# A change to a kernel

A Trainium2 kernel in Tile for eight cores. Each change is traced through the code before it is run; then its result is given, and at the end why.

## The inputs

From the reference program:

~~~python
kernel_name = 'mk_seq_postln_d1_jaxref_r8_7fd003'
~~~

The reference program's inputs, by name, type and shape, before any split over the cores:

~~~text
L0_attn_x: bfloat16 [8, 256, 128]
L0_ffn_wqkv: bfloat16 [2, 128, 1536]
L0_ffn_q_scale: bfloat16 [2, 64]
L0_ffn_k_scale: bfloat16 [2, 64]
L0_ffn_wo: bfloat16 [2, 512, 128]
L0_ffn_ln_g: bfloat16 [2, 128]
L0_ffn_ln_b: bfloat16 [2, 128]
L0_ffn_w1: bfloat16 [2, 128, 682]
L0_ffn_b1: bfloat16 [2, 682]
L0_ffn_w2: bfloat16 [2, 341, 128]
L0_ffn_b2: bfloat16 [2, 128]
~~~

## The kernel

This version passes the check below.

~~~python
import math
from contextlib import ExitStack
import ml_dtypes
import numpy as np
import concourse.bass as bass
from concourse import mybir
F32 = mybir.dt.float32
BF = mybir.dt.bfloat16
ALU = mybir.AluOpType
ACT = mybir.ActivationFunctionType
AX = mybir.AxisListType
NEG = -1.0e30
LN_EPS = 1e-5
SS_SCALE = float(2.0**20)
R_BACK = float(2.0**10)
R_CLIP = 1e12 / R_BACK
LN_EXP_SET = "natural_log_exp_and_others"
GELU_SET = "gelu_and_others"
CT1 = 136
def input_shard_spec():
    return {"L0_attn_x": (("core_a", "core_b", "hbm"), None, None)}
def _consts():
    p = np.arange(128)
    ident = np.eye(128, dtype=np.float32)
    m0 = np.where((p[None, :] <= p[:, None]) & (p[:, None] - p[None, :] <= 64), 0.0, NEG)
    m1 = np.full((128, 128), NEG)
    for q in range(64):
        for c in range(64):
            if c <= q:
                m1[q, c] = 0.0
                m1[64 + q, 64 + c] = 0.0
            if c >= q:
                m1[q, 64 + c] = 0.0
                m1[64 + q, c] = 0.0
    cen = ident - 1.0 / 128.0
    ones_mean = np.full((128, 128), 1.0 / 128.0)
    mask4 = np.zeros((128, 4))
    mask4[p, (p // 8) % 4] = 1.0
    ind = np.zeros((128, 2))
    ind[:64, 0] = 1.0
    ind[64:, 1] = 1.0
    one = np.ones((128, 2))
    itop, ibot = ident.copy(), ident.copy()
    itop[64:] = 0.0
    ibot[:64] = 0.0
    pack = [ident, mask4, ind, one, m0, m0.T, m1, m1.T, cen, ones_mean, itop, ibot]
    names = ["ident", "mask4", "ind", "one", "m0", "mt0", "m1", "mt1", "cen", "mean", "itop", "ibot"]
    offs, o = {}, 0
    for n, a in zip(names, pack):
        offs[n] = (o, a.shape[1])
        o += a.shape[1]
    arr = np.concatenate(pack, axis=1).astype(ml_dtypes.bfloat16)
    n = 256
    dh = 64
    half = np.arange(0, dh, 2, dtype=np.float64)
    inv = 1.0 / 10000.0 ** (half / dh)
    t = np.arange(n, dtype=np.float64)
    fr = t[:, None] * inv[None, :]
    base = (half + 0.4 * dh) / (1.4 * dh)
    sc = base[None, :] ** ((t - n // 2) / 32.0)[:, None]
    cos, sin = np.cos(fr), np.sin(fr)
    tab = np.zeros((2, 128, 2, 2, 64))
    for s, f in ((0, sc * 8.0), (1, 1.0 / sc)):
        f = f * R_BACK
        c2 = np.concatenate([cos * f, cos * f], axis=1)
        s2 = np.concatenate([sin * f, -sin * f], axis=1)
        tab[:, :, 0, s, :] = c2.reshape(2, 128, 64)
        tab[:, :, 1, s, :] = s2.reshape(2, 128, 64)
    tab = tab.transpose(1, 0, 2, 3, 4).reshape(128, 512).astype(np.float32)
    return arr, offs, tab
def kernel(tc, ins, outs):
    nc = tc.nc
    E = mybir.EngineType
    with ExitStack() as st:
        sb = st.enter_context(tc.tile_pool(name="sb", bufs=1))
        wk = st.enter_context(tc.tile_pool(name="wk", bufs=2))
        ps = st.enter_context(tc.tile_pool(name="ps", bufs=8, space=bass.MemoryType.PSUM))
        st.enter_context(tc.manual_schedule(engines={E.PE, E.Activation, E.DVE, E.Pool, E.SP}))
        _body(tc, nc, sb, wk, ps, ins, outs)
def _body(tc, nc, sb, wk, ps, ins, outs):
    x_in = ins["L0_attn_x"]
    wqkv_in, wo_in = ins["L0_ffn_wqkv"], ins["L0_ffn_wo"]
    w1_in, w2_in = ins["L0_ffn_w1"], ins["L0_ffn_w2"]
    carr, offs, tabarr = _consts()
    cdram = nc.inline_tensor(carr, name="consts_bf")
    tdram = nc.inline_tensor(tabarr, name="rope_tab")
    def bank(shape, dt=F32):
        return ps.tile(shape, dt, name="bank")
    V, S, G, T = nc.vector, nc.scalar, nc.gpsimd, nc.tensor
    mm = T.matmul
    acc = dict(start=False, stop=True, skip_group_check=True)
    ct1 = sb.tile([128, CT1], BF, name="ct1")
    ct2 = sb.tile([128, carr.shape[1] - CT1], BF, name="ct2")
    xt = sb.tile([128, 2, 128], BF, name="xt")
    nc.scalar.dma_start(out=ct1[:], in_=cdram[:, 0:CT1])
    nc.sync.dma_start(out=xt[:], in_=x_in[0].rearrange("(p two) d -> p two d", two=2))
    S.preload_act_table_set(LN_EXP_SET)
    def C(n):
        o, w = offs[n]
        return ct1[:, o : o + w] if o < CT1 else ct2[:, o - CT1 : o - CT1 + w]
    ident = C("ident")
    W, WO, W1, W2 = [], [], [], []
    for l in range(2):
        W.append(sb.tile([128, 3, 8, 64], BF, name=f"wqkv{l}"))
        WO.append(sb.tile([128, 4, 128], BF, name=f"wo{l}"))
        W1.append(sb.tile([128, 2, 384], BF, name=f"w1_{l}"))
        W2.append(sb.tile([128, 3, 128], BF, name=f"w2_{l}"))
    tabf = sb.tile([128, 512], F32, name="tabf")
    qsk = sb.tile([128, 2, 2, 64], BF, name="qsk")
    lnr = sb.tile([4, 128], BF, name="lnr")
    b1r = sb.tile([1, 2, 2, 384], BF, name="b1r")
    b2r = sb.tile([2, 2, 128], BF, name="b2r")
    b2f = sb.tile([1, 128], BF, name="b2f")
    onesz = sb.tile([2, 257], BF, name="onesz")
    xv = sb.tile([128, 16, 9], BF, name="xv")
    H = [sb.tile([128, 257], BF, name=f"h{l}") for l in range(2)]
    OT = [sb.tile([128, 4, 257], BF, name=f"ot{l}") for l in range(2)]
    U = [sb.tile([128, 3, 257], BF, name=f"u{l}") for l in range(2)]
    epst = sb.tile([128, 1], F32, name="epst")
    V.memset(epst[:], LN_EPS)
    mhalf = sb.tile([128, 1], F32, name="mhalf")
    V.memset(mhalf[:], -0.5)
    G.memset(xv[:], 1.0)
    G.memset(onesz[:], 1.0)
    G.memset(onesz[:, 0:1], 0.0)
    G.memset(onesz[0:1, 0:1], 1.0)
    G.memset(b2r[:], 0.0)
    G.memset(H[0][:, 0:1], 0.0)
    G.memset(H[0][0:64, 256:257], 0.0)
    G.memset(b1r[:, :, :, 341:384], 0.0)
    for l in range(2):
        G.memset(W1[l][:, :, 341:384], 0.0)
        G.memset(W2[l][:, 2, :], 0.0)
        G.memset(OT[l][:, :, 0:1], 0.0)
        G.memset(U[l][:, :, 0:1], 0.0)
    nc.sync.dma_start(out=tabf[:], in_=tdram[:, :])
    for s, nm in ((0, "L0_ffn_q_scale"), (1, "L0_ffn_k_scale")):
        nc.sync.dma_start(out=qsk[:, :, s, :], in_=ins[nm][:, :].unsqueeze(0).to_broadcast([128, 2, 64]))
    nc.sync.dma_start(out=W[0][:].rearrange("p s h d -> p (s h d)"), in_=wqkv_in[0])
    nc.sync.dma_start(out=ct2[:], in_=cdram[:, CT1:])
    for l in range(2):
        if l:
            nc.sync.dma_start(out=W[l][:].rearrange("p s h d -> p (s h d)"), in_=wqkv_in[l])
        for g in range(2):
            nc.sync.dma_start(
                out=WO[l][64 * g : 64 * g + 64, :, :],
                in_=wo_in[l, 256 * g : 256 * g + 256, :].rearrange("(i d) m -> d i m", d=64),
            )
        nc.sync.dma_start(out=W1[l][:, :, 0:341], in_=w1_in[l].rearrange("p (s c) -> p s c", s=2))
        if not l:
            nc.sync.dma_start(out=lnr[0:2, :], in_=ins["L0_ffn_ln_g"][:, :])
            nc.sync.dma_start(out=lnr[2:4, :], in_=ins["L0_ffn_ln_b"][:, :])
            nc.sync.dma_start(
                out=b1r[:, :, :, 0:341], in_=ins["L0_ffn_b1"][:, :].rearrange("l (s c) -> l s c", s=2).unsqueeze(0)
            )
            for f in range(2):
                fs = slice(64 * f, 64 * f + 64)
                nc.sync.dma_start(out=b2r[f : f + 1, :, fs], in_=ins["L0_ffn_b2"][:, fs].unsqueeze(0))
            nc.sync.dma_start(out=b2f[:], in_=ins["L0_ffn_b2"][1:2, :])
        nc.sync.dma_start(out=W2[l][:, 0:2, :], in_=w2_in[l, 0:256, :].rearrange("(c p) m -> p c m", p=128))
        nc.sync.dma_start(out=W2[l][0:85, 2, :], in_=w2_in[l, 256:341, :])
    def ln_tok(src_ap, out_ap, tag):
        stt = wk.tile([128, 6], F32, name="bst_" + tag)
        V.bn_stats(stt[:], src_ap)
        mv = wk.tile([128, 2], F32, name="bmv_" + tag)
        V.bn_aggr(mv[:], stt[:])
        r = wk.tile([128, 1], F32, name="rs_" + tag)
        if tag == "z":
            ve = wk.tile([128, 1], F32, name="ve_" + tag)
            G.tensor_tensor(ve[:], mv[:, 1:2], epst[:], op=ALU.add)
            G.tensor_tensor(r[:], ve[:], mhalf[:], op=ALU.pow)
        else:
            lv = wk.tile([128, 1], F32, name="lv_" + tag)
            S.activation(lv[:], mv[:, 1:2], ACT.Ln, bias=epst[:])
            S.activation(r[:], lv[:], ACT.Exp, scale=-0.5)
        V.tensor_scalar(out_ap, src_ap, mv[:, 0:1], r[:], op0=ALU.subtract, op1=ALU.mult)
    RS = [None, None]
    def prep_rs(l):
        rs = sb.tile([128, 8], F32, name=f"wors{l}")
        V.tensor_reduce(rs[:], WO[l][:].rearrange("p i (f m) -> p (i f) m", f=2), axis=AX.X, op=ALU.add)
        V.tensor_scalar(rs[:], rs[:], -1.0 / 128.0, None, op0=ALU.mult)
        RS[l] = rs
    x0 = sb.tile([128, 2, 128], BF, name="x0")
    xTs = sb.tile([128, 128], BF, name="xTs")
    xm4 = sb.tile([128, 4, 128], BF, name="xm4")
    pxT = [bank([128, 128]), bank([128, 128])]
    for b in pxT:
        mm(b[:], xt[:, 0, :], ident, start=True, stop=True)
    S.activation(xTs[:], pxT[0][:], ACT.Copy)
    V.tensor_tensor(
        xm4[:],
        pxT[1][:].unsqueeze(1).to_broadcast([128, 4, 128]),
        C("mask4").unsqueeze(2).to_broadcast([128, 4, 128]),
        op=ALU.mult,
    )
    S.activation(xv[:, :, 0:8], xt[:, 0, :].rearrange("p (h e) -> p h e", h=16), ACT.Copy)
    sc0 = 1.0 / math.sqrt(8.0)
    negm0 = sb.tile([128, 16], BF, name="negm0")
    P0 = sb.tile([128, 16, 64], BF, name="P0")
    sbk = []
    for rg in range(4):
        b = bank([128, 4, 64])
        sbk.append(b)
        r = slice(32 * rg, 32 * rg + 32)
        for sg in range(2):
            c = slice(64 * sg, 64 * sg + 64)
            mm(b[c, :, :], xTs[r, c], xm4[r, :, c], start=True, stop=True, tile_position=(32 * rg, 64 * sg))
    po = bank([128, 16, 9])
    for rg in range(4):
        V.tensor_reduce(negm0[:, 4 * rg : 4 * rg + 4], sbk[rg][:], axis=AX.X, op=ALU.max, negate=True)
    def s0_max(rg):
        for sg in range(2):
            c = slice(64 * sg, 64 * sg + 64)
            for j in range(4):
                k = 4 * rg + j
                mm(sbk[rg][c, j, :], negm0[c, k : k + 1].to_broadcast([64, 64]), ident[c, c], **acc)
        S.activation(P0[:, 4 * rg : 4 * rg + 4, :], sbk[rg][:], ACT.Exp, scale=sc0)
    def s0_pv(rg):
        for h in range(4 * rg, 4 * rg + 4):
            for sg in range(2):
                c = slice(64 * sg, 64 * sg + 64)
                mm(po[c, h, :], P0[c, h, :], xv[c, h, :], start=True, stop=True)
    s0_max(0)
    s0_max(1)
    for rg in range(4):
        if rg + 2 < 4:
            s0_max(rg + 2)
        s0_pv(rg)
    ln_tok(xt[:, 1, :], x0[:, 1, :], "a")
    prep_rs(0)
    rd0 = sb.tile([128, 16], F32, name="rd0")
    V.reciprocal(rd0[:], po[:, :, 8])
    a0 = sb.tile([128, 16, 8], F32, name="a0")
    V.tensor_tensor(a0[:], po[:, :, 0:8], rd0[:].unsqueeze(2).to_broadcast([128, 16, 8]), op=ALU.mult)
    r0 = sb.tile([128, 128], F32, name="r0")
    V.tensor_tensor(r0[:], a0[:].rearrange("p h e -> p (h e)"), xt[:, 0, :], op=ALU.add)
    ln_tok(r0[:], x0[:, 0, :], "b")
    pT0 = [bank([128, 2, 128]), bank([128, 2, 128])]
    for b in pT0:
        for par in (1, 0):
            mm(b[:, par, :], x0[:, par, :], ident, start=True, stop=True)
    pv = [b[:].rearrange("p r i -> p i r") for b in pT0]
    S.activation(H[0][0:64, 0:256].rearrange("p (i r) -> p i r", r=2), pv[0][0:64], ACT.Copy)
    V.tensor_copy(H[0][64:128, 1:257].rearrange("p (i r) -> p i r", r=2), pv[1][64:128])
    lnc = sb.tile([128, 4], F32, name="lnc")
    lbc = sb.tile([128, 2], BF, name="lbc")
    tab, WOC, B1C = [None] * 2, [None] * 2, [None] * 2
    def prep_tab(l):
        tb = sb.tile([128, 2, 2, 8, 64], BF, name=f"tab{l}")
        tab[l] = tb
        for t in range(2):
            for ab in range(2):
                o = 128 * (2 * t + ab)
                G.tensor_tensor(
                    tb[:, t, ab].rearrange("p (i s) d -> p i (s d)", s=2),
                    tabf[:, o : o + 128].unsqueeze(1).to_broadcast([128, 4, 128]),
                    qsk[:, l, :, :].rearrange("p s d -> p (s d)").unsqueeze(1).to_broadcast([128, 4, 128]),
                    op=ALU.mult,
                )
    def prep_ln():
        plc = bank([128, 4])
        mm(plc[:], lnr[:], ident[0:4, 0:4], start=True, stop=True)
        V.tensor_copy(lnc[:], plc[:])
        V.tensor_copy(lbc[:], plc[:, 2:4])
    def prep_wo(l):
        woc = sb.tile([128, 4, 2, 128], BF, name=f"woc{l}")
        rsv = RS[l][:].rearrange("p (i f) -> p i f", f=2)
        for f in range(2):
            same = slice(64 * f, 64 * f + 64)
            other = slice(64 - 64 * f, 128 - 64 * f)
            sbc = rsv[:, :, f : f + 1].to_broadcast([128, 4, 64])
            G.tensor_tensor(woc[:, :, f, same], WO[l][:, :, same], sbc, op=ALU.add)
            G.tensor_copy(woc[:, :, f, other], sbc)
        WOC[l] = woc
    def prep_bias(l):
        pb = bank([128, 6])
        for s in range(2):
            for c in range(3):
                k = 3 * s + c
                cs = slice(128 * c, 128 * c + 128)
                mm(pb[:, k : k + 1], b1r[0:1, l, s, cs], onesz[0:1, 1:2], start=(k == 0), stop=True, skip_group_check=True)
                mm(pb[:, k : k + 1], W1[l][:, s, cs], lbc[:, l : l + 1], **acc)
        b1c = sb.tile([128, 6], BF, name=f"b1c{l}")
        V.tensor_copy(b1c[:], pb[:])
        B1C[l] = b1c
    QK, VT = {}, {}
    def attention(l, t):
        Hl, Wl, tb = H[l], W[l], tab[l]
        c0 = 128 * t
        hT = Hl[:, c0 : c0 + 128]
        AB = wk.tile([128, 2, 4, 2, 2, 64], BF, name="AB")
        sqs, pqks = [], []
        for g in range(2):
            pqT = bank([128, 4, 128])
            for c in range(4):
                s, h = c % 2, 4 * g + 2 * (c // 2)
                mm(pqT[:, c, :], Wl[:, s, h : h + 2, :].rearrange("p h d -> p (h d)"), hT, start=True, stop=True)
            sq = wk.tile([128, 4, 128], BF, name=f"sq{g}")
            S.activation(sq[:], pqT[:], ACT.Square)
            sqs.append(sq)
        yield
        pss = bank([128, 16])
        for g in range(2):
            pqk = bank([128, 8, 64])
            mm(
                pqk[:].rearrange("p (h s) d -> p h s d", s=2),
                hT,
                Wl[:, 0:2, 4 * g : 4 * g + 4, :].rearrange("p s h d -> p h s d"),
                start=True,
                stop=True,
            )
            for c in range(4):
                k = 8 * g + 4 * (c // 2) + c % 2
                mm(pss[:, k : k + 3 : 2], sqs[g][:, c, :], C("ind"), start=True, stop=True)
            lns = wk.tile([128, 8], F32, name="lns")
            S.activation(lns[:], pss[:, 8 * g : 8 * g + 8], ACT.Ln, scale=SS_SCALE)
            rr = wk.tile([128, 8], F32, name="rr")
            S.activation(rr[:], lns[:], ACT.Exp, scale=-0.5)
            qn = wk.tile([128, 8, 64], BF, name="qn")
            V.scalar_tensor_tensor(
                qn[:], rr[:].unsqueeze(2).to_broadcast([128, 8, 64]), R_CLIP, pqk[:], op0=ALU.min, op1=ALU.mult
            )
            A = AB[:, 0, :, :, g, :].rearrange("p i s d -> p (i s) d")
            B = AB[:, 1, :, :, g, :].rearrange("p i s (f e) -> p (i s) f e", f=2)
            V.tensor_tensor(A, qn[:], tb[:, t, 0], op=ALU.mult)
            for f in range(2):
                es, eo = slice(32 * f, 32 * f + 32), 1 - f
                V.tensor_tensor(B[:, :, eo, :], qn[:, :, es], tb[:, t, 1, :, es], op=ALU.mult)
            yield
        pvv = bank([128, 512])
        mm(pvv[:], hT, Wl[:, 2, :, :], start=True, stop=True)
        v = wk.tile([128, 8, 64], BF, name=f"v{t}")
        S.activation(v[:].rearrange("p h d -> p (h d)"), pvv[:], ACT.Copy)
        VT[t] = v
        if t == 1:
            pvm = bank([128, 512])
            mm(pvm[0:64, :], Hl[:, 128:192], Wl[:, 2, :, :], start=True, stop=True)
            mm(pvm[64:128, :], Hl[:, 64:128], Wl[:, 2, :, :], start=True, stop=True)
            vm = wk.tile([128, 8, 64], BF, name="vmix")
            S.activation(vm[:].rearrange("p h d -> p (h d)"), pvm[:], ACT.Copy)
        yield
        qk = wk.tile([128, 4, 2, 128], BF, name=f"qk{t}")
        QK[t] = qk
        for hf in range(2):
            pr = bank([128, 2, 2, 128])
            for ii in range(2):
                i = 2 * hf + ii
                for s in range(2):
                    mm(pr[:, ii, s, :], AB[:, 0, i, s].rearrange("p g d -> p (g d)"), ident, start=True, stop=False)
                    mm(pr[:, ii, s, :], AB[:, 1, i, s].rearrange("p g d -> p (g d)"), ident, start=False, stop=True)
            S.activation(qk[:, 2 * hf : 2 * hf + 2, :, :], pr[:], ACT.Copy)
        yield
        k0 = QK[0]
        mS, mT = (C("m0"), C("mt0")) if t == 0 else (C("m1"), C("mt1"))
        negm = wk.tile([128, 8], BF, name="negm")
        pSs = []
        for g in range(2):
            pS = bank([128, 4, 128])
            mm(pS[:], ident, mS.unsqueeze(1).to_broadcast([128, 4, 128]), start=True, stop=True)
            pSs.append(pS)
        grs = [slice(0, 64), slice(64, 128)]
        for i in range(4):
            for g, gr in enumerate(grs):
                mm(pSs[g][:, i, 0:64], qk[gr, i, 0, :], qk[gr, i, 1, 0:64], **acc)
            for g, gr in enumerate(grs):
                if t == 1:
                    mm(pSs[g][0:64, i, 64:128], qk[gr, i, 0, 0:64], k0[gr, i, 1, 64:128], **acc)
                mm(pSs[g][64:128, i, 64:128], qk[gr, i, 0, 64:128], qk[gr, i, 1, 64:128], **acc)
        for g in range(2):
            pS = pSs[g]
            V.tensor_reduce(negm[:, 4 * g : 4 * g + 4], pS[:], axis=AX.X, op=ALU.max, negate=True)
        pSTs = []
        for g in range(2):
            pST = bank([128, 4, 128])
            mm(pST[:], ident, mT.unsqueeze(1).to_broadcast([128, 4, 128]), start=True, stop=True)
            pSTs.append(pST)
        for i in range(4):
            if t == 0:
                for g, gr in enumerate(grs):
                    mm(pSTs[g][0:64, i, :], qk[gr, i, 1, 0:64], qk[gr, i, 0, :], **acc)
                    mm(pSTs[g][64:128, i, 64:128], qk[gr, i, 1, 64:128], qk[gr, i, 0, 64:128], **acc)
            else:
                for g, gr in enumerate(grs):
                    mm(pSTs[g][0:64, i, :], qk[gr, i, 1, 0:64], qk[gr, i, 0, :], **acc)
                    mm(pSTs[g][64:128, i, 0:64], k0[gr, i, 1, 64:128], qk[gr, i, 0, 0:64], **acc)
                for g, gr in enumerate(grs):
                    mm(pSTs[g][64:128, i, 64:128], qk[gr, i, 1, 64:128], qk[gr, i, 0, 64:128], **acc)
        yield
        PT = []
        for g in range(2):
            for i in range(4):
                k = 4 * g + i
                mm(pSTs[g][:, i, :], negm[:, k : k + 1].to_broadcast([128, 128]), ident, **acc)
            pt = wk.tile([128, 4, 128], BF, name=f"pt{g}")
            S.activation(pt[:], pSTs[g][:], ACT.Exp)
            PT.append(pt)
        yield
        pd = bank([128, 8])
        pn = bank([128, 4, 128])
        for g in range(2):
            for i in range(4):
                mm(pd[:, 4 * g + i : 4 * g + i + 1], PT[g][:, i, :], C("one")[:, 0:1], start=True, stop=True)
        for i in range(4):
            for g, gr in enumerate(grs):
                h = 4 * g + i
                if t == 0:
                    mm(pn[gr, i, :], v[:, h, :], PT[g][:, i, :], start=True, stop=True)
                else:
                    mm(pn[gr, i, 0:64], vm[:, h, :], PT[g][:, i, 0:64], start=True, stop=True)
            if t == 1:
                for g, gr in enumerate(grs):
                    h = 4 * g + i
                    mm(pn[gr, i, 64:128], v[:, h, :], PT[g][:, i, 64:128], start=True, stop=True)
        rd = wk.tile([128, 8], BF, name="rd")
        with nc.allow_low_precision(reason="softmax denominators multiply bf16 values"):
            V.reciprocal(rd[:], pd[:])
        nsb = wk.tile([128, 4, 128], BF, name="nsb")
        S.activation(nsb[:], pn[:], ACT.Copy)
        pR = bank([128, 4, 128])
        for i in range(4):
            for g in range(2):
                k = 4 * g + i
                mm(pR[64 * g : 64 * g + 64, i, :], rd[:, k : k + 1].to_broadcast([128, 64]), ident, start=True, stop=True)
        V.tensor_tensor(OT[l][:, :, 1 + c0 : 129 + c0], nsb[:], pR[:], op=ALU.mult)
        yield
    PGA = {}
    def ffn_a(l, t):
        c0 = 128 * t
        ph = bank([128, 128])
        mm(ph[:], C("cen"), H[l][:, c0 : c0 + 128], start=True, stop=False)
        for f in range(2):
            o = c0 + 1 - f
            for i in range(4):
                mm(ph[:], WOC[l][:, i, f, :], OT[l][:, i, o : o + 128], start=False, stop=(f == 1 and i == 3))
        sq = wk.tile([128, 128], BF, name="hsq")
        S.activation(sq[:], ph[:], ACT.Square)
        pvr = bank([128, 128])
        mm(pvr[:], C("mean"), sq[:], start=True, stop=True)
        pg = bank([128, 3, 128])
        pa = bank([128, 3, 128])
        for pp, s in ((pg, 1), (pa, 0)):
            mm(pp[:], ident, B1C[l][:, 3 * s : 3 * s + 3].unsqueeze(2).to_broadcast([128, 3, 128]), start=True, stop=True)
        PGA[t] = pg, pa
        lv = wk.tile([128, 128], F32, name="hlv")
        S.activation(lv[:], pvr[:], ACT.Ln, bias=epst[:])
        r = wk.tile([128, 128], F32, name="hrs")
        S.activation(r[:], lv[:], ACT.Exp, scale=-0.5)
        hn = wk.tile([128, 128], BF, name="hn")
        V.scalar_tensor_tensor(hn[:], ph[:], lnc[:, l : l + 1], r[:], op0=ALU.mult, op1=ALU.mult)
        yield
        for pp, s in ((pg, 1), (pa, 0)):
            for c in range(3):
                mm(pp[:, c, :], W1[l][:, s, 128 * c : 128 * c + 128], hn[:], **acc)
        gl = wk.tile([128, 3, 128], BF, name="gl")
        S.activation(gl[:], pg[:], ACT.Gelu)
        V.tensor_tensor(U[l][:, :, 1 + c0 : 129 + c0], pa[:], gl[:], op=ALU.mult)
    def next_a(l, t):
        c0 = 128 * t
        n = 128 + t
        ph = bank([128, 129])
        mm(ph[:, 0:n], ident, H[l][:, c0 : c0 + n], start=True, stop=True)
        mm(ph[:, 0:n], b2r[:, l, :], onesz[:, c0 : c0 + n], **acc)
        for i in range(4):
            for f in range(2):
                rows = slice(64 * f, 64 * f + 64)
                o = c0 + 1 - f
                m = 128 + t * f
                mm(ph[rows, 0:m], WO[l][:, i, rows], OT[l][:, i, o : o + m], **acc)
        return ph
    def next_b(l, t, ph):
        c0 = 128 * t
        n = 128 + t
        for c in range(3):
            for f in range(2):
                rows = slice(64 * f, 64 * f + 64)
                o = c0 + 1 - f
                m = 128 + t * f
                mm(ph[rows, 0:m], W2[l][:, c, rows], U[l][:, c, o : o + m], **acc)
        V.tensor_copy(H[l + 1][:, c0 : c0 + n], ph[:, 0:n])
    mine = sb.tile([128, 2, 128], BF, name="mine")
    def final_a(t):
        c = slice(1 + 128 * t, 129 + 128 * t)
        pz = bank([128, 128])
        mm(pz[:], onesz[0:1, 1:129], b2f[:], start=True, stop=True)
        for hh in H:
            mm(pz[:], hh[:, 128 * t : 128 * t + 128], C("itop"), **acc)
            mm(pz[:], hh[:, c], C("ibot"), **acc)
        for i in range(4):
            mm(pz[:], OT[1][:, i, c], WO[1][:, i, :], **acc)
        return pz
    def final_b(t, pz):
        c = slice(1 + 128 * t, 129 + 128 * t)
        for k in range(3):
            mm(pz[:], U[1][:, k, c], W2[1][:, k, :], **acc)
        ln_tok(pz[:], mine[:, t, :], "z")
    prep_tab(0)
    prep_ln()
    prep_wo(0)
    for l in range(2):
        ga = [attention(l, 0), attention(l, 1)]
        fa = [ffn_a(l, 0), ffn_a(l, 1)]
        for t in (0, 0, 0, 1, 0, 1, 0, 1, 0, 1, 0, 1):
            next(ga[t])
        if l == 0:
            prep_rs(1)
            prep_bias(0)
            prep_tab(1)
            prep_wo(1)
        for t in (0, 1, 1):
            next(ga[t])
        next(fa[0])
        next(ga[1])
        next(fa[1])
        S.preload_act_table_set(GELU_SET)
        nx = [next_a(l, t) if l == 0 else final_a(t) for t in range(2)]
        for t in range(2):
            next(fa[t], None)
        if l == 0:
            S.preload_act_table_set(LN_EXP_SET)
            for t in range(2):
                next_b(l, t, nx[t])
            prep_bias(1)
        else:
            for t in range(2):
                final_b(t, nx[t])
    every = sb.tile([128, 8, 2, 128], BF, name="every")
    with tc.collective(replica_groups=[list(range(8))], shared_outs=[every[:]], sems=1) as cc:
        (recv,) = cc.sems
        cc.remote_dma_broadcast_einops(
            every[:].rearrange("p r t d -> p r (t d)"),
            mine[:].rearrange("p t d -> p (t d)"),
            remote_sem=recv,
            repeat="R p f -> S p R f",
        )
        cc.wait_inc(recv, 16, acquire=[every[:]])
    o = outs[0]
    for t in range(2):
        eng = nc.sync if t == 0 else nc.scalar
        eng.dma_start(
            out=o[:, 128 * t : 128 * t + 128, :].rearrange("r p d -> p r d"),
            in_=every[:, :, t, :],
        )
~~~

## The check

Each version is built for the chip and then run in the instruction-level simulator with its race detector on. The run must end, and the outputs must be finite and agree with the reference within bounds. A version can fail by a data race, a semaphore race, a deadlock, NaN or inf, wrong values, a read of memory that it has not written, or a refusal by the build. The simulator fills memory that was never written with NaN and refuses most reads of bytes that still belong to an earlier tile. Tile gives a tile its slot at its first write; tiles of one tag take their slots in the order in which the code first writes them, while other ready work may be reordered; a deadlock over slots is found when the kernel is built.

## Change 1, to the kernel above

~~~diff
--- before.py
+++ after.py
@@ -76,8 +76,10 @@
         wk = st.enter_context(tc.tile_pool(name="wk", bufs=2))
         ps = st.enter_context(tc.tile_pool(name="ps", bufs=8, space=bass.MemoryType.PSUM))
         st.enter_context(tc.manual_schedule(engines={E.PE, E.Activation, E.DVE, E.Pool, E.SP}))
-        _body(tc, nc, sb, wk, ps, ins, outs)
-def _body(tc, nc, sb, wk, ps, ins, outs):
+        every = sb.tile([128, 8, 2, 128], BF, name="every")
+        cc = st.enter_context(tc.collective(replica_groups=[list(range(8))], shared_outs=[every[:]], sems=2))
+        _body(tc, nc, sb, wk, ps, cc, every, ins, outs)
+def _body(tc, nc, sb, wk, ps, cc, every, ins, outs):
     x_in = ins["L0_attn_x"]
     wqkv_in, wo_in = ins["L0_ffn_wqkv"], ins["L0_ffn_wo"]
     w1_in, w2_in = ins["L0_ffn_w1"], ins["L0_ffn_w2"]
@@ -118,8 +120,6 @@
     U = [sb.tile([128, 3, 257], BF, name=f"u{l}") for l in range(2)]
     epst = sb.tile([128, 1], F32, name="epst")
     V.memset(epst[:], LN_EPS)
-    mhalf = sb.tile([128, 1], F32, name="mhalf")
-    V.memset(mhalf[:], -0.5)
     G.memset(xv[:], 1.0)
     G.memset(onesz[:], 1.0)
     G.memset(onesz[:, 0:1], 0.0)
@@ -159,21 +159,24 @@
             nc.sync.dma_start(out=b2f[:], in_=ins["L0_ffn_b2"][1:2, :])
         nc.sync.dma_start(out=W2[l][:, 0:2, :], in_=w2_in[l, 0:256, :].rearrange("(c p) m -> p c m", p=128))
         nc.sync.dma_start(out=W2[l][0:85, 2, :], in_=w2_in[l, 256:341, :])
-    def ln_tok(src_ap, out_ap, tag):
+    junk = sb.tile([128, 512], BF, name="junk")
+    V.memset(junk[:], 0.0)
+    def warm(b, n, w):
+        for _ in range(n):
+            mm(b, junk[:, 0:128], junk[:, 0:w], start=True, stop=True)
+    def ln_stats(src_ap, tag, rows=slice(0, 128)):
         stt = wk.tile([128, 6], F32, name="bst_" + tag)
-        V.bn_stats(stt[:], src_ap)
+        V.bn_stats(stt[rows], src_ap)
         mv = wk.tile([128, 2], F32, name="bmv_" + tag)
-        V.bn_aggr(mv[:], stt[:])
+        V.bn_aggr(mv[rows], stt[rows])
         r = wk.tile([128, 1], F32, name="rs_" + tag)
-        if tag == "z":
-            ve = wk.tile([128, 1], F32, name="ve_" + tag)
-            G.tensor_tensor(ve[:], mv[:, 1:2], epst[:], op=ALU.add)
-            G.tensor_tensor(r[:], ve[:], mhalf[:], op=ALU.pow)
-        else:
-            lv = wk.tile([128, 1], F32, name="lv_" + tag)
-            S.activation(lv[:], mv[:, 1:2], ACT.Ln, bias=epst[:])
-            S.activation(r[:], lv[:], ACT.Exp, scale=-0.5)
-        V.tensor_scalar(out_ap, src_ap, mv[:, 0:1], r[:], op0=ALU.subtract, op1=ALU.mult)
+        lv = wk.tile([128, 1], F32, name="lv_" + tag)
+        S.activation(lv[rows], mv[rows, 1:2], ACT.Ln, bias=epst[rows])
+        S.activation(r[rows], lv[rows], ACT.Exp, scale=-0.5)
+        return mv, r
+    def ln_apply(src_ap, out_ap, st, rows=slice(0, 128)):
+        mv, r = st
+        V.tensor_scalar(out_ap, src_ap, mv[rows, 0:1], r[rows], op0=ALU.subtract, op1=ALU.mult)
     RS = [None, None]
     def prep_rs(l):
         rs = sb.tile([128, 8], F32, name=f"wors{l}")
@@ -184,8 +187,10 @@
     xTs = sb.tile([128, 128], BF, name="xTs")
     xm4 = sb.tile([128, 4, 128], BF, name="xm4")
     pxT = [bank([128, 128]), bank([128, 128])]
+    warm(pxT[0][:], 6, 128)
     for b in pxT:
         mm(b[:], xt[:, 0, :], ident, start=True, stop=True)
+    lna = ln_stats(xt[:, 1, :], "a")
     S.activation(xTs[:], pxT[0][:], ACT.Copy)
     V.tensor_tensor(
         xm4[:],
@@ -193,6 +198,7 @@
         C("mask4").unsqueeze(2).to_broadcast([128, 4, 128]),
         op=ALU.mult,
     )
+    ln_apply(xt[:, 1, :], x0[:, 1, :], lna)
     S.activation(xv[:, :, 0:8], xt[:, 0, :].rearrange("p (h e) -> p h e", h=16), ACT.Copy)
     sc0 = 1.0 / math.sqrt(8.0)
     negm0 = sb.tile([128, 16], BF, name="negm0")
@@ -226,15 +232,15 @@
         if rg + 2 < 4:
             s0_max(rg + 2)
         s0_pv(rg)
-    ln_tok(xt[:, 1, :], x0[:, 1, :], "a")
-    prep_rs(0)
     rd0 = sb.tile([128, 16], F32, name="rd0")
     V.reciprocal(rd0[:], po[:, :, 8])
     a0 = sb.tile([128, 16, 8], F32, name="a0")
     V.tensor_tensor(a0[:], po[:, :, 0:8], rd0[:].unsqueeze(2).to_broadcast([128, 16, 8]), op=ALU.mult)
     r0 = sb.tile([128, 128], F32, name="r0")
     V.tensor_tensor(r0[:], a0[:].rearrange("p h e -> p (h e)"), xt[:, 0, :], op=ALU.add)
-    ln_tok(r0[:], x0[:, 0, :], "b")
+    lnb = ln_stats(r0[:], "b")
+    prep_rs(0)
+    ln_apply(r0[:], x0[:, 0, :], lnb)
     pT0 = [bank([128, 2, 128]), bank([128, 2, 128])]
     for b in pT0:
         for par in (1, 0):
@@ -325,7 +331,7 @@
             V.tensor_tensor(A, qn[:], tb[:, t, 0], op=ALU.mult)
             for f in range(2):
                 es, eo = slice(32 * f, 32 * f + 32), 1 - f
-                V.tensor_tensor(B[:, :, eo, :], qn[:, :, es], tb[:, t, 1, :, es], op=ALU.mult)
+                (G if g == 0 else V).tensor_tensor(B[:, :, eo, :], qn[:, :, es], tb[:, t, 1, :, es], op=ALU.mult)
             yield
         pvv = bank([128, 512])
         mm(pvv[:], hT, Wl[:, 2, :, :], start=True, stop=True)
@@ -451,6 +457,7 @@
         for pp, s in ((pg, 1), (pa, 0)):
             for c in range(3):
                 mm(pp[:, c, :], W1[l][:, s, 128 * c : 128 * c + 128], hn[:], **acc)
+        yield
         gl = wk.tile([128, 3, 128], BF, name="gl")
         S.activation(gl[:], pg[:], ACT.Gelu)
         V.tensor_tensor(U[l][:, :, 1 + c0 : 129 + c0], pa[:], gl[:], op=ALU.mult)
@@ -478,65 +485,93 @@
                 mm(ph[rows, 0:m], W2[l][:, c, rows], U[l][:, c, o : o + m], **acc)
         V.tensor_copy(H[l + 1][:, c0 : c0 + n], ph[:, 0:n])
     mine = sb.tile([128, 2, 128], BF, name="mine")
-    def final_a(t):
-        c = slice(1 + 128 * t, 129 + 128 * t)
-        pz = bank([128, 128])
-        mm(pz[:], onesz[0:1, 1:129], b2f[:], start=True, stop=True)
-        for hh in H:
-            mm(pz[:], hh[:, 128 * t : 128 * t + 128], C("itop"), **acc)
-            mm(pz[:], hh[:, c], C("ibot"), **acc)
-        for i in range(4):
-            mm(pz[:], OT[1][:, i, c], WO[1][:, i, :], **acc)
+    def final_a(l, t):
+        pz = bank([128, 2, 128])
+        rows = slice(64 * t, 64 * t + 64)
+        for par in range(2):
+            o = 128 * t + par
+            ca, cb = slice(o, o + 127, 2), slice(o + 1, o + 128, 2)
+            mm(pz[rows, par, :], onesz[0:1, 1:65], b2f[:], start=(par == 0), stop=True, skip_group_check=True)
+            for hh in H:
+                mm(pz[rows, par, :], hh[:, ca], C("itop"), **acc)
+                mm(pz[rows, par, :], hh[:, cb], C("ibot"), **acc)
+            for i in range(4):
+                mm(pz[rows, par, :], OT[1][:, i, cb], WO[1][:, i, :], **acc)
         return pz
     def final_b(t, pz):
-        c = slice(1 + 128 * t, 129 + 128 * t)
-        for k in range(3):
-            mm(pz[:], U[1][:, k, c], W2[1][:, k, :], **acc)
-        ln_tok(pz[:], mine[:, t, :], "z")
+        rows = slice(64 * t, 64 * t + 64)
+        for par in range(2):
+            o = 1 + 128 * t + par
+            for k in range(3):
+                mm(pz[rows, par, :], U[1][:, k, o : o + 127 : 2], W2[1][:, k, :], **acc)
+        stt = wk.tile([128, 2, 6], F32, name="bst_z")
+        mv = wk.tile([128, 2, 2], F32, name="bmv_z")
+        for par in range(2):
+            V.bn_stats(stt[rows, par, :], pz[rows, par, :])
+        for par in range(2):
+            V.bn_aggr(mv[rows, par, :], stt[rows, par, :])
+        r = wk.tile([128, 2], F32, name="rs_z")
+        lv = wk.tile([128, 2], F32, name="lv_z")
+        S.activation(lv[rows], mv[rows, :, 1], ACT.Ln, bias=epst[rows])
+        S.activation(r[rows], lv[rows], ACT.Exp, scale=-0.5)
+        for par in range(2):
+            V.tensor_scalar(
+                mine[rows, par, :],
+                pz[rows, par, :],
+                mv[rows, par, 0:1],
+                r[rows, par : par + 1],
+                op0=ALU.subtract,
+                op1=ALU.mult,
+            )
     prep_tab(0)
     prep_ln()
     prep_wo(0)
     for l in range(2):
         ga = [attention(l, 0), attention(l, 1)]
         fa = [ffn_a(l, 0), ffn_a(l, 1)]
-        for t in (0, 0, 0, 1, 0, 1, 0, 1, 0, 1, 0, 1):
+        na = next_a if l == 0 else final_a
+        for t in (0, 0, 0, 1, 0, 1, 0, 1, 0, 1):
+            next(ga[t])
+        if l == 0:
+            prep_bias(0)
+        for t in (0, 1):
             next(ga[t])
         if l == 0:
             prep_rs(1)
-            prep_bias(0)
             prep_tab(1)
             prep_wo(1)
-        for t in (0, 1, 1):
+            prep_bias(1)
+        for t in (0, 1):
             next(ga[t])
         next(fa[0])
         next(ga[1])
+        next(fa[0])
+        nx = [na(l, 0)]
         next(fa[1])
         S.preload_act_table_set(GELU_SET)
-        nx = [next_a(l, t) if l == 0 else final_a(t) for t in range(2)]
+        nx.append(na(l, 1))
+        next(fa[1])
         for t in range(2):
             next(fa[t], None)
-        if l == 0:
-            S.preload_act_table_set(LN_EXP_SET)
-            for t in range(2):
+        S.preload_act_table_set(LN_EXP_SET)
+        for t in range(2):
+            if l == 0:
                 next_b(l, t, nx[t])
-            prep_bias(1)
-        else:
-            for t in range(2):
+            else:
                 final_b(t, nx[t])
-    every = sb.tile([128, 8, 2, 128], BF, name="every")
-    with tc.collective(replica_groups=[list(range(8))], shared_outs=[every[:]], sems=1) as cc:
-        (recv,) = cc.sems
-        cc.remote_dma_broadcast_einops(
-            every[:].rearrange("p r t d -> p r (t d)"),
-            mine[:].rearrange("p t d -> p (t d)"),
-            remote_sem=recv,
-            repeat="R p f -> S p R f",
-        )
-        cc.wait_inc(recv, 16, acquire=[every[:]])
+                rows = slice(64 * t, 64 * t + 64)
+                cc.remote_dma_broadcast_einops(
+                    every[rows].rearrange("p r t d -> p r (t d)"),
+                    mine[rows].rearrange("p t d -> p (t d)"),
+                    remote_sem=cc.sems[t],
+                    repeat="R p f -> S p R f",
+                )
     o = outs[0]
     for t in range(2):
+        rows = slice(64 * t, 64 * t + 64)
+        cc.wait_inc(cc.sems[t], 16, acquire=[every[rows]])
         eng = nc.sync if t == 0 else nc.scalar
         eng.dma_start(
-            out=o[:, 128 * t : 128 * t + 128, :].rearrange("r p d -> p r d"),
-            in_=every[:, :, t, :],
+            out=o[:, 128 * t : 128 * t + 128, :].rearrange("r (p two) d -> p r (two d)", two=2),
+            in_=every[rows].rearrange("p r t d -> p r (t d)"),
         )
~~~

### Trace

1. The hunks, in order.
   - `every` is allocated first in `sb`, and the collective opens before the body with `sems=2`.
   - `mhalf` is removed.
   - `ln_tok` is split into `ln_stats` and `ln_apply`. `junk` and `warm` are added.
   - `warm(pxT[0][:], 6, 128)` is added. The "a" normalisation moves up, and `prep_rs(0)` moves between `ln_stats` and `ln_apply` of "b".
   - For g = 0, the B products move to Pool.
   - `ffn_a` gets a second `yield`.
   - `final_a` and `final_b` use a `[128, 2, 128]` bank with rows 64t to 64t+63 and a parity axis.
   - The driver loops over `ga`, `fa` and `nx` are rewritten. `prep_bias(1)` moves up.
   - The broadcast and the output are split per t, on 64 partitions each.

2. `mhalf` and `ve_z`. Their only readers were the `tag == "z"` lines, which go too. `epst` stays and is written by `V.memset(epst[:], LN_EPS)`. No name is left dangling.

3. `warm`. `junk` is `[128, 512]` BF, zeroed on VectorE before use, and the matmul reads `junk[:, 0:128]` twice. It writes `pxT[0]`, 128 fp32 columns, six times with `start=True`. The real `mm(b[:], xt[:, 0, :], ident, start=True, stop=True)` follows on the same engine, and the Trainium skill's PSUM page says matmuls complete in program order, so that value stands.

4. `ln_stats` and `ln_apply`. With `rows=slice(0, 128)` the operands equal the old ones. "a" reads `xt[:, 1, :]` after the DMA that fills `xt`, and writes `x0[:, 1, :]`, first read by the `pT0` matmuls. `prep_rs(0)` sits before `prep_wo(0)`, which reads `RS[0]`. Nothing is read before its write here.

5. Pool products. `qn`, `tb` and `AB` are all SBUF tiles, so the rule that Pool cannot touch PSUM is not met. The `pr` matmuls read AB later, a dependency that Tile tracks across engines. Legal.

6. `final_a` indices. For t=1, par=1, o is 129. `ca` is 129..255 step 2, 64 columns; `cb` is `slice(130, 257, 2)`, 130..256, 64 columns, and H, OT have 257. Row 64t+j then holds token 128t+2j+par, which matches `"r (p two) d -> p r (two d)"` for p = 0..63 of the half. `onesz[0:1, 1:65]` gives M = 64. In bounds.

7. Accumulation flags. `start=(par == 0)` clears the bits over the bank and the two quadrants of `rows`. The par=1 group writes columns 128..255 of that bank with bits still clear, so its first matmul overwrites and the rest add. The two groups use disjoint columns, and only the first carries the clear. Each t has its own bank, so no clear reaches the other t.

8. Do the generators still run all their parts? Take `ffn_a` first: it now yields after `hn` and after the `pp` matmuls, three parts. `fa[0]` gets two `next` calls, then `next(fa[t], None)`; `fa[1]` likewise. Three each, complete.

9. Now `attention`. Its yields are: after `sqs.append` (1); inside the g loop twice (2, 3); after `v`/`vm` (4); after `qk` (5); after the pST scores (6); after `PT` (7); after the OT write (8). There are eight parts, and part 8 holds `V.tensor_tensor(OT[l][:, :, 1 + c0 : 129 + c0], nsb[:], pR[:], op=ALU.mult)`. The diff adds or removes no yield in it.

10. Count calls before the change. `(0, 0, 0, 1, 0, 1, 0, 1, 0, 1, 0, 1)` gives ga[0] seven and ga[1] five. `(0, 1, 1)` makes 8 and 7. `next(ga[1])` makes 8 and 8. All parts ran.

11. Count calls after it. `(0, 0, 0, 1, 0, 1, 0, 1, 0, 1)` gives six and four. The first `(0, 1)` makes 7 and 5. The second `(0, 1)` makes 8 and 6. `next(ga[1])`, between the two `next(fa[0])`, makes ga[1] seven. No other line advances it, and the next trip of l builds fresh generators. So part 8 of `attention(l, 1)` never runs, for either l.

12. Consequence. With t=1, c0=128, part 8 would write `OT[l][:, :, 129:257]`. Who else writes these columns? `G.memset(OT[l][:, :, 0:1], 0.0)` covers column 0, and `attention(l, 0)` covers 1..128. Nobody writes 129..256.

13. First read. `next(fa[1])` at l=0 runs `ffn_a(0, 1)`: for f=0, o=129, and `OT[l][:, i, o : o + 128]` spans 129..256, entirely unwritten; for f=1, o=128, only column 128 is written. Does t=0 read there earlier? `ffn_a(0, 0)` uses o=1 and o=0, columns up to 128, and `next_a(0, 0)` has the same span. So the first read of those bytes is on TensorE in `ffn_a(0, 1)`, on every core and every schedule.

14. Could the build stop earlier over PSUM slots? There are eight. At `prep_bias(0)` two pST banks of t=0 are open, plus `pb`. After ga[1] part 6, two pST are open; `ffn_a(0, 0)` peaks at six. Part 7 frees the pST banks, leaving `pg`, `pa`. `nx` makes three, `ffn_a(l, 1)` peaks at seven, and `nx[1]` leaves six. No eighth is exceeded. The skipped part leaves no bank waiting, because `pd`, `pn` and `pR` are never made.

15. Final waits. Each t has its own semaphore, `cc.sems[t]`, with `wait_inc(cc.sems[t], 16, ...)` and an acquire on the same `every[rows]`. The two broadcasts do not share a count. The builder's treatment of a collective opened this early is not among the printed lines. The source rows of `mine` are written by `final_b` first.

16. Weighing. The missing eighth call on `ga[1]` is certain, and precedes any question about the collective. The forecast is a read of never-written `OT[0][:, :, 129:257]` in `ffn_a(0, 1)`. G is forecast, with E as the form it might otherwise be noticed in.

Verdict before the run: it reads memory that it has not written, or goes out of bounds (chance of passing: 3 in 100).

### Result

The version read memory that it had not written, or went out of bounds.

~~~text
concourse.bass_interp.WorkerFailure: Worker process crashed during simulation: 1 (exit code 1), 2 (exit code 1), 3 (exit code 1), 4 (exit code 1), 5 (exit code 1), 6 (exit code 1), 7 (exit code 1), 8 (exit code 1)
Worker 1 raised RuntimeError: Attempt to read data for sbuf tensor ot0_133 (id: 28) accessed memory that's uninitialized
(The other workers' errors are in this exception's `raised`, and on stderr.)
~~~

## Trying a fix

Steps 11 to 13 found this fault. Worker 1's `ot0_133` is `OT[0]`, whose columns 129 to 256 `ffn_a(0, 1)` reads unwritten. A repair owes `ga[1]` its eighth call before `next(fa[1])`, for both l; the old tuple `(0, 1, 1)` supplies it and brings part 7 ahead of `next(fa[0])`.

~~~diff
--- before.py
+++ after.py
@@ -542,5 +542,5 @@
             prep_wo(1)
             prep_bias(1)
-        for t in (0, 1):
+        for t in (0, 1, 1):
             next(ga[t])
         next(fa[0])
~~~

`ga[1]` now gets 4 + 1 + 2 + 1 = 8 calls, so part 8 writes columns 129 to 256 before `ffn_a(l, 1)` reads them. In part 8, `pd`, `pn` and `pR` join `pg` and `pa`: five banks. The peak after it stays at seven of eight. What the first fault may have hidden is the early collective and the 64-row tail; their counts and indices hold on paper, so a pass is likely. Chance of passing: 88 in 100.

The patched version passed the check.

The run confirms that the eighth call on `ga[1]` removes the failure; the patched version was not run on a chip. The patch cures the fault and keeps every hunk of the change. It gives up only the place of part 7 of t=1 behind the first `next(fa[0])`. A second `next(ga[1])` before `next(fa[1])` would also supply the missing call, but that placement was not run. No run tested the early collective or the 64-row tail alone.

## Why change 1 failed

The deciding rule comes from the code itself, where a Python generator part issues its instructions only if it is called. Before the change, the driver's tuples and the single `next(ga[1])` together called every part of both generators. A run on a chip would go wrong as well: the normalised attention output of t=1 is never computed into `OT`, so whatever lies there feeds the result.

The trace in hindsight. The forecast was right. Step 11 decided it by counting the calls on `ga[1]` against the parts of step 9, and steps 12 and 13 hold. Step 15 left the early-opened collective open as a matter of unseen builder lines. The patched version keeps that collective, both semaphores, the Pool products and the parity layout, and it passes, so together they do not fail the check. Its bank use with the eighth part restored builds too.

To carry over. When a change reshuffles hand-driven `next` calls on generators, count the calls each generator gets against its parts, and check who writes the buffer that the last part fills.
